# A change to a kernel

A Trainium2 kernel in raw Bass. Each change is traced through the code before it is run; then its result is given, and at the end why.

## The inputs

From the reference program:

~~~python
kernel_name = 'mk_conv_seq_d2_conv_nchw192_r2_9e36c9'
~~~

The reference program's inputs, by name, type and shape:

~~~text
x: float32 [8, 96, 64, 64]
L0_conv_plk_filter: float32 [96, 1, 17, 17]
L0_conv_bn1_gamma: float32 [96]
L0_conv_bn1_beta: float32 [96]
L0_conv_bn1_mean: float32 [96]
L0_conv_bn1_var: float32 [96]
L0_conv_pw_weight: float32 [96, 96]
L0_conv_bn2_gamma: float32 [96]
L0_conv_bn2_beta: float32 [96]
L0_conv_bn2_mean: float32 [96]
L0_conv_bn2_var: float32 [96]
L0_conv_se_w1: float32 [32, 96]
L0_conv_se_b1: float32 [32]
L0_conv_se_w2: float32 [96, 32]
L0_conv_se_b2: float32 [96]
L0_conv_gamma: float32 [1]
L1_conv_ln_g: float32 [96]
L1_conv_ln_b: float32 [96]
L1_conv_W_in: float32 [96, 384]
L1_conv_conv_w: float32 [192, 4]
L1_conv_conv_b: float32 [192]
L1_conv_W_xproj: float32 [192, 38]
L1_conv_W_dt: float32 [6, 192]
L1_conv_b_dt: float32 [192]
L1_conv_A_log: float32 [192, 16]
L1_conv_D: float32 [192]
L1_conv_W_out: float32 [192, 96]
~~~

## The kernel

This version passes the check below. Parts that the changes do not touch are left out, as marked.

~~~python
from contextlib import ExitStack
from functools import partial
import concourse.bass as bass
from concourse import mybir
F32 = mybir.dt.float32
BF16 = mybir.dt.bfloat16
ALU = mybir.AluOpType
ACT = mybir.ActivationFunctionType
AX_X = mybir.AxisListType.X
P = 128
B, C, H, W = 8, 96, 64, 64
L = H * W
BN_EPS = 1e-5
LN_EPS = 1e-5
K = 17
PAD = K // 2
XH = W // 2
SHIFTS = PAD + 1
CB = 4
BATCHES = C // CB
FCOLS = SHIFTS * 2
FROWS = 2 * K
CY, CX = 16, 4
ROWS = CY + 2 * PAD
CELLS = 2 * PAD // CX + 1
CELL = CELLS * CX
NCY = H // CY
NEAR = CELLS // 2
XC = W // CX
XP = XC + 2 * NEAR
YG = 4
NYG = CY // YG
DI = 192
HALF = DI // 2
DS = 16
DR = 6
DCONV = 4
T = 1024
SL = 512
NS = L // SL
CHUNKS = L // T
HALO = DCONV - 1
XN = T + 2 * HALO
GC = P // DS
UNITS = DI // GC
HU = UNITS // 2
QN = 32 // GC
ITERS = B * CHUNKS
EXP_LN = 6
LEAD = 8
POOL_UNITS = (2, 6, 10, 14, 18, 22)
def upper(ap):
    return ap.bitcast(BF16)[:, 1::2]
def upper3(ap):
    return ap.bitcast(BF16)[:, :, 1::2]
def wait(eng, sem, count, when=True):
    if when is True or not isinstance(when, (bool, int)) or when:
        eng.wait_ge(sem, count)
def over_slices(eng, *stages):
    most = max(lead for lead, _ in stages)
    def image(b, last=False):
        for s in range(NS):
            for lead, what in stages:
                if s + lead < NS:
                    what(b, s + lead)
                elif not last:
                    what(b + 1, s + lead - NS)
# ... lines 68 to 75 left out
def over_first(eng, *stages):
    most = max(lead for lead, _ in stages)
    for s in range(-most, NS):
        for lead, what in stages:
            if 0 <= s + lead < NS:
                what(0, s + lead)
def over_last(eng, *stages):
    most = max(lead for lead, _ in stages)
    for s in range(-most, NS):
        for lead, what in stages:
            if 0 <= s + lead < NS:
                what(s + lead)
def after(eng, sem, count):
    if not isinstance(count, int) or count > 0:
        eng.wait_ge(sem, count)
def load_exp_ln(nc):
    nc.scalar.add_instruction(mybir.InstLoadActFuncSet(name=nc.get_next_instruction_name(), act_func_set_id=EXP_LN, ins=[], outs=[]))
def convolution(nc, d, hs):
    with ExitStack() as ctx:
        def sb(name, shape, dt=F32):
            return ctx.enter_context(nc.sbuf_tensor(name, shape, dt))
        def sem(name):
            return ctx.enter_context(nc.semaphore(name))
# ... lines 99 to 114 left out
        pw = [ctx.enter_context(nc.psum_tensor(f"pw{i}", [P, SL], F32)) for i in range(2)]
        pc = [ctx.enter_context(nc.psum_tensor(f"pc{i}", [P, SL], F32)) for i in range(CB)]
# ... lines 117 to 133 left out
        NCONST = 3 + 3 + 4
        X_DMAS = 2 + 2 * 3
# ... lines 136 to 147 left out
                    def put(p, q, a, lo, n):
                        sp.dma_start(xraw[buf][p:p + n, q, :], rows[a, lo:lo + n, cols]).then_inc(x_in[buf], 16)
# ... lines 150 to 179 left out
                def take(s, buf):
                    nc.gpsimd.tensor_copy(part[buf][:, :, :], upper3(wide[:, :, bass.ds(s * (CB * CELL), CB * CELL)])).then_inc(part_ready, 1)
# ... lines 182 to 192 left out
                def evacuate_weights(s, buf, yg, batches_before):
                    bank = yg % 2
                    if batches_before is not None:
                        act.wait_ge(conv_done[buf], CB * batches_before)
                    act.wait_ge(w_ready, NYG * s + yg + 1)
                    src = pw[bank][:, 0:YG * CB * CELL].rearrange("p (y n o) -> p y n o", y=YG, o=CX)
                    to = toep[buf][:, :, yg * YG * CX:(yg + 1) * YG * CX].rearrange("p n (y o) -> p y n o", o=CX)
                    nc.scalar.copy(to, src).then_inc(w_evac[bank], 1)
# ... lines 201 to 253 left out
                def batch_norm(s, buf, loads):
                    dve.wait_ge(x_in[buf], 16 * X_DMAS * loads)
                    for c in range(CB):
                        at = s * CB + c
                        for h in range(2):
                            rows = slice(64 * h, 64 * h + 64)
                            src = xraw[buf][:, :, :].rearrange("p q (c b x) -> p q c b x", c=CB, b=B)
                            for k, cells in enumerate((slice(0, 1), slice(1, NCY - 1), slice(NCY - 1, NCY))):
                                last = nc.vector.tensor_scalar(xpad[buf][rows, c, cells, :, NEAR:NEAR + XC], src[:, cells, c, :, h::2],
                                                               scale[0:2 * ROWS, k, bass.ds(at, 1)], shift[0:2 * ROWS, k, bass.ds(at, 1)], ALU.mult, ALU.add)
                    last.then_inc(x_ready, 1)
# ... lines 265 to 273 left out
                def weights(s, buf, yg):
                    bank = yg % 2
                    if yg == 0:
                        pe.wait_ge(part_ready, s + 1)
                    pe.wait_ge(w_evac[bank], (NYG // 2) * s + yg // 2)
                    for r in range(YG):
                        for h in range(2):
                            last = nc.tensor.matmul(pw[bank][64 * h:64 * h + 64, r * CB * CELL:(r + 1) * CB * CELL],
                                                    bands[:, yg * YG + r, :, :].rearrange("p a y -> p (a y)"),
                                                    part[buf][:, h, :],
                                                    start=True, stop=True, skip_group_check=True)
                    last.then_inc(w_ready, 1)
# ... lines 286 to 305 left out
def tap_rows():
    pieces = []
    for tap in range(DCONV):
        lo = 0
        while lo < C:
            j, at = divmod(tap * C + lo, P)
            hi = min(C, lo + P - at)
            pieces.append((tap, lo, hi, j, at))
            lo = hi
    return pieces
def channel_rows():
    return [(0, 0, 0, 0, HALF), (0, HALF, 1, 0, P - HALF), (1, 0, 1, P - HALF, HALF), (1, 64, 1, P - HALF, HALF)]
# ... lines 318 to 329 left out
        for tap, lo, hi, j, at in tap_rows():
# ... lines 331 to 333 left out
        for col, at, h, lo, hi in channel_rows():
# ... lines 335 to 351 left out
def pointwise(nc, d, hs, gate, w):
    with ExitStack() as ctx:
        def sb(name, shape, dt=F32):
            return ctx.enter_context(nc.sbuf_tensor(name, shape, dt))
        def sem(name):
            return ctx.enter_context(nc.semaphore(name))
        HID = 32
        GROUPS = B * XH // 4
        GPB = GROUPS // B
# ... lines 361 to 380 left out
        pt = [ctx.enter_context(nc.psum_tensor(f"pt{i}", [P, SL], F32)) for i in range(2)]
        pp = [ctx.enter_context(nc.psum_tensor(f"pp{i}", [P, SL], F32)) for i in range(2)]
        ps = [ctx.enter_context(nc.psum_tensor(f"ps{i}", [P, SL], F32)) for i in range(2)]
# ... lines 384 to 402 left out
            def _(sp):
                for dst, src in loads:
                    sp.dma_start(dst, src).then_inc(p_in, 16)
                for b in range(B):
                    sp.wait_ge(gelu_done, GPB * (b + 1))
                    sp.dma_start(d["act_scr"][b], act_out[b % 2][:, :, :].rearrange("c y x -> c (y x)")).then_inc(g_out[b % 2], 16)
                for i in range(2):
                    sp.wait_ge(g_out[i], 16 * (B // 2))
            @block.gpsimd
            def _(pool):
                for dst, src in mixer.loads:
                    pool.dma_start(dst, src).then_inc(w_loaded, 16)
# ... lines 415 to 417 left out
                def mix(g):
                    pe.wait_ge(t_evac, g + 1)
                    if g >= 2:
                        pe.wait_ge(gelu_done, g - 1)
                    nc.tensor.matmul(pp[g % 2][0:C, :], wpw[:, :], ht[g % 2][:, :], start=True, stop=True).then_inc(mixed, 1)
# ... lines 423 to 507 left out
def normalise(nc, d, gate, w):
    RING = 8
    NX = 4
    with ExitStack() as ctx:
        def sb(name, shape, dt=F32):
            return ctx.enter_context(nc.sbuf_tensor(name, shape, dt))
        def sem(name):
            return ctx.enter_context(nc.semaphore(name))
# ... lines 516 to 528 left out
        px = [ctx.enter_context(nc.psum_tensor(f"px{i}", [P, SL], F32)) for i in range(NX)]
        pv = [ctx.enter_context(nc.psum_tensor(f"pv{i}", [P, SL], F32)) for i in range(NX)]
# ... lines 531 to 537 left out
        centred = sem("centred")
# ... lines 539 to 545 left out
        with nc.Block() as block:
# ... lines 547 to 552 left out
                def load(b, s):
                    r = s % RING
                    after(sp, added, NS * b + s - RING + 1)
                    sp.dma_start(h_in[:, r, :], d["act_scr"][b, :, s * SL:(s + 1) * SL]).then_inc(loaded[r], 16)
                    sp.dma_start(x_in[:, r, :], d["x_tok"][b, :, s * SL:(s + 1) * SL]).then_inc(loaded[r], 16)
# ... lines 558 to 570 left out
                def add(b, s):
                    r = s % RING
                    dve.wait_ge(loaded[r], 32 * (NS // RING * b + s // RING + 1))
                    after(dve, centred, NS * b + s - RING + 1)
                    nc.vector.scalar_tensor_tensor(x1[:, r, :], h_in[:, r, :], gate[:, bass.ds(b, 1)], x_in[:, r, :],
                                                   ALU.mult, ALU.add).then_inc(added, 1)
                def scale(b, s):
                    r = s % RING
                    dve.wait_ge(rs_ready, NS * b + s + 1)
                    after(dve, affine, NS * b + s - RING + 1)
                    nc.vector.scalar_tensor_tensor(xs[:, r, :], px[s % NX][0:C, :], lng[:, 0:1], rs[:, r, :],
                                                   ALU.mult, ALU.mult).then_inc(scaled, 1)
                def shift(b, s):
                    r = s % RING
                    dve.wait_ge(scaled, NS * b + s + 1)
                    after(dve, stored[r], 16 * (NS // RING * b + s // RING))
                    nc.vector.tensor_scalar(xo[:, r, :], xs[:, r, :], lng[:, 1:2], None, ALU.add).then_inc(affine, 1)
                over_first(dve, (5, add), (1, scale), (0, shift))
            @block.tensor
            def _(pe):
                pe.wait_ge(centrer_made, 1)
                def centre(b, s):
                    pe.wait_ge(added, NS * b + s + 1)
                    after(pe, scaled, NS * b + s - NX + 1)
                    nc.tensor.matmul(px[s % NX][0:C, :], centrer[:, :], x1[:, s % RING, :], start=True, stop=True).then_inc(centred, 1)
                def variance(b, s):
                    pe.wait_ge(squared, NS * b + s + 1)
                    after(pe, ln_ready, NS * b + s - NX + 1)
                    nc.tensor.matmul(pv[s % NX][0:C, :], averager[:, :], sq[:, s % RING, :], start=True, stop=True).then_inc(var_ready, 1)
                over_first(pe, (3, centre), (1, variance))
            @block.scalar
            def _(act):
                act.wait_ge(ln_set, 1)
                def square(b, s):
                    act.wait_ge(centred, NS * b + s + 1)
                    after(act, var_ready, NS * b + s - RING + 1)
                    nc.scalar.activation(sq[:, s % RING, :], px[s % NX][0:C, :], ACT.Square).then_inc(squared, 1)
                def invert(b, s):
                    r = s % RING
                    act.wait_ge(var_ready, NS * b + s + 1)
                    after(act, rs_ready, NS * b + s - RING + 1)
                    nc.scalar.activation(ln[:, r, :], pv[s % NX][0:C, :], ACT.Ln, bias=eps[:, 0:1]).then_inc(ln_ready, 1)
                    after(act, scaled, NS * b + s - RING + 1)
                    act.wait_ge(ln_ready, NS * b + s + 1)
                    nc.scalar.activation(rs[:, r, :], ln[:, r, :], ACT.Exp, scale=-0.5).then_inc(rs_ready, 1)
                def store(b, s):
                    act.wait_ge(affine, NS * b + s + 1)
                    act.dma_start(xn[b, :, HALO + s * SL:HALO + (s + 1) * SL], xo[:, s % RING, :]).then_inc(stored[s % RING], 16)
                over_first(act, (4, square), (2, invert), (0, store))
def scan(nc, d, w, gate_all):
    with ExitStack() as ctx:
        def sb(name, shape, dt=F32):
            return ctx.enter_context(nc.sbuf_tensor(name, shape, dt))
        def sem(name):
            return ctx.enter_context(nc.semaphore(name))
        def pair(name, make=None):
            return [(make or sem)(f"{name}{i}") for i in range(2)]
        DRIVE_LAG, SCAN_LAG, C_LAG = 1, 2, 3
        BY_POOL = POOL_UNITS
        POOL_QUADS = tuple(sorted({n % 8 // 2 for n in BY_POOL}))
        POOL_LEAD = 2
        NDA, NSLOT, NHR, NHC = 4, 3, 4, 6
        NBLK = SL // P
# ... lines 634 to 663 left out
        ntok = sb("ntok", [P, NBLK, C])
        squares = sb("squares", [P, NBLK, C])
        nout = sb("nout", [C, SL])
        u_ps = [ctx.enter_context(nc.psum_tensor(f"u_ps{i}", [P, 2 * SL], F32)) for i in range(NSLOT)]
        y_ps = ctx.enter_context(nc.psum_tensor("y_ps", [P, SL], F32))
        prep_ps = ctx.enter_context(nc.psum_tensor("prep_ps", [P, SL], F32))
# ... lines 670 to 683 left out
        prep_out = sem("prep_out")
# ... lines 685 to 702 left out
        y_sum = sem("y_sum")
        gated = sem("gated")
        projected = sem("projected")
        res_ready = sem("res_ready")
# ... lines 707 to 709 left out
        centred = sem("centred_first")
        tokens_out = sem("tokens_out")
        norm_step = sem("norm_step")
        tokens_scaled = sem("tokens_scaled")
        turned_back = sem("turned_back_first")
        norm_out = sem("norm_out")
        norm_stored = sem("norm_stored_first")
        CARRY_AT = 10
        SKIP_AT = 3
        NPREP = 10
        PART = (slice(0, SL), slice(SL, T), slice(T, T + SL))
        HALVES = (slice(0, T), slice(T, T + SL))
        SILU_AT = 0
        LOW_AT = 1
        DT_AT = (3, 4, 5)
        CONV_AT = ((13, 14, 14), (15, 16, 16), (17, 18, 18))
        SUM_AT = (7, 8, 9)
        U_AT = (10, 12)
        BSPLIT_AT = 5
        XN_AT = 0
        FIRST_LOAD_AT = 13
        BC_AT, B_RAW_AT, B_SPLIT_STORE_AT, STACK_AT = 4, 5, 7, 8
        B_AT = (11, 13)
        C_AT = (14, 16, 18, 20)
        DT_STORE_AT = (10, 12)
        U_STORE_AT = (12, 14)
        TAP_ROWS = tap_rows()
        NG = UNITS // 8
        SLICE_AT, Z_AT = 15, (21, 22)
        SUM_Y_AT, PROJECT_AT, RES_AT, OUT_STORE_AT = (0, 10), 11, 12, 13
        NORM_IN_AT, NORM_GATE_AT, CENTRE_AT, TOKENS_AT, SQUARE_AT, SCALE_AT = 5, 10, 12, 13, 14, 15
        TURN_AT, NORM_OUT_AT, NORM_STORE_AT = 20, 21, 22
        NORM_PASSES = 2 * (ITERS - CHUNKS)
        CHANNELS = (slice(0, SL), slice(SL, SL + SL // 2))
        SLICE_DMAS = 7
        Y_STORE_AT = tuple(8 * (g + 1) + 1 if g < NG - 1 else UNITS for g in range(NG))
        NPD = len(BY_POOL)
        NDD = UNITS - NPD
        def by_dve(n):
            return sum(1 for m in range(n) if m not in BY_POOL)
        def by_pool(n):
            return n - by_dve(n)
        def drives(n, pn):
            return NDD * pn + by_dve(n + 1)
        def pool_drives(n, pn):
            return NPD * pn + by_pool(n + 1)
        def group(n):
            return n // 8, n % 8 // 2, n % 2
        def place(n, dr):
            g = NG * dr + n // 8
            return g % 2, g // 2 + 1
        def earlier(lag, u, n, it, dr):
            if isinstance(u, int) and u < lag:
                return None
            if n >= lag:
                return u - lag, n - lag, it, dr
            return u - lag, n - lag + UNITS, it - (1 - dr), 1 - dr
        def later(lead, u, n, it, dr):
            if n + lead < UNITS:
                return u + lead, n + lead, it, dr
            return u + lead, n + lead - UNITS, it + dr, 1 - dr
        OUT_LAG = 2 * CHUNKS
        def slice_of(it):
            return it // CHUNKS - 1, (it + 1) % CHUNKS * T
        def norm_slice(it, dr):
            return it // CHUNKS + 1, it * 3 % CHUNKS * T + dr * SL
        def run(eng, *tasks):
            def ahead(kind, pn):
                for m in range(UNITS):
                    for has, what in tasks:
                        if has == kind:
                            what(m, pn, 0, pn, (False, False))
# ... lines 782 to 819 left out
        with nc.Block() as block:
            @block.sync
            def _(sp):
                def ready(*counts):
                    return [c if isinstance(c, int) else sp.snap(sp.to_reg(c)) for c in counts]
                def tokens(it, dr):
                    return it % CHUNKS * T if dr == 0 else it % CHUNKS * -T + (CHUNKS - 1) * T
                def rows_by_four(scr, g):
                    return scr[g, :, :, :].rearrange("c b t -> c (b t)").unsqueeze(1).broadcast_to([32, 4, 2 * T])
                def load_dt(u, n, it, dr):
                    pn = 2 * it + dr
                    stored, free = ready(16 * 4 * (pn + 1), u - 8)
                    if n == 0:
                        sp.wait_ge(dt_stored[0], stored)
                    if n == 16:
                        sp.wait_ge(dt_stored[1], stored)
                    wait(sp, decay_ready, free, not isinstance(u, int) or u >= 16)
                    r, _ = place(n, dr)
                    sp.dma_start(dt_rep[r][:, :, :].rearrange("p b t -> p (b t)"), rows_by_four(d["dt_scr"][dr], n // 8)).then_inc(dt_in[r], 16)
# ... lines 839 to 852 left out
                def front(u, n, it, dr):
                    if isinstance(u, int) and u == 0:
                        sp.wait_ge(u_in[0], 16)
                    if n % 8 == 3:
                        load_dt(*later(5, u, n, it, dr))
                    if n % 8 == 5:
                        load_u(*later(3, u, n, it, dr))
                def conv(m, pn, it, dr, beside):
                    if m == XN_AT:
                        counts = (16 * (pn - 1) if beside[1] else 16 * (NORM_PASSES + 1), NPREP * (pn - 1) + 3)
                        stored, done = ready(*counts)
                        it = it if isinstance(it, int) else it % ITERS
                        wait(sp, prep_done, done, not isinstance(pn, int) or pn > 0)
                        wait(sp, norm_stored, stored, not isinstance(pn, int) or pn > 1)
                        for tap, lo, hi, j, at in TAP_ROWS:
                            first = tokens(it, dr) + (tap if dr == 0 else 2 * HALO - tap)
                            sp.dma_start(xn[at:at + hi - lo, j, :], d["xn_scr"][it // CHUNKS, lo:hi, bass.ds(first, T)]).then_inc(xn_in, 16)
                def prep(m, pn, it, dr, beside):
                    first = isinstance(pn, int) and pn == 0
                    bc = d["bc_scr"][dr]
# ... lines 873 to 905 left out
                    for h in range(2):
                        if m == DT_STORE_AT[h]:
                            made, free = ready(NPREP * pn + 9 + h, UNITS * (pn - 1))
                            sp.wait_ge(prep_out, made)
                            wait(sp, decay_ready, free, not first)
                            for j in range(4):
# ... lines 912 to 929 left out
                def back(m, p, it, dr):
                    if m in Y_STORE_AT:
                        g = Y_STORE_AT.index(m)
                        made, = ready(NG * p + g + 1)
                        sp.wait_ge(y_ready, made)
                        for b in range(2):
                            for i in range(2):
                                at = 32 * (2 * b + i)
                                row = 32 * (2 * g + b)
                                sp.dma_start(d["y_scr"][dr][it // CHUNKS, row:row + 32, bass.ds(tokens(it, dr) + i * SL, SL)],
                                             y_sb[at:at + 32, :]).then_inc(y_stored, 16)
                def gate(m, k, it, dr, norming):
                    if m == SLICE_AT:
                        image, at = slice_of(it)
# ... lines 944 to 950 left out
                        for to, scr in ((y_fwd, d["y_scr"][0]), (y_bwd, d["y_scr"][1])):
                            sp.dma_start(to[:, 0:SL], scr[image, 0:P, bass.ds(at, SL)]).then_inc(slice_in, 16)
                            for s in range(2):
                                sp.dma_start(to[64 * s:64 * s + 64, SL:], scr[image, P:DI, bass.ds(at + s * (SL // 2), SL // 2)]).then_inc(slice_in, 16)
                def slice_out(m, k, it, dr, norming):
                    if m == OUT_STORE_AT:
                        image, at = slice_of(it)
                        made, = ready(k + 1)
                        sp.wait_ge(res_ready, made)
                        sp.dma_start(d["out"][image, :, bass.ds(at + dr * SL, SL)], res[:, :]).then_inc(out_stored, 16)
                def norm(m, p, it, dr, slicing):
                    if m == NORM_IN_AT:
                        image, at = norm_slice(it, dr)
                        free, = ready(p + 1)
                        sp.wait_ge(centred, free)
                        sp.dma_start(gate_now[:, :], gate_all[:, bass.ds(image, 1)]).then_inc(norm_in, 16)
                        sp.dma_start(nh[:, :], d["act_scr"][image, :, bass.ds(at, SL)]).then_inc(norm_in, 16)
                        sp.dma_start(nx[:, :], d["x_tok"][image, :, bass.ds(at, SL)]).then_inc(norm_in, 16)
                    if m == NORM_STORE_AT:
                        image, at = norm_slice(it, dr)
                        made, = ready(p + 1)
                        sp.wait_ge(norm_out, made)
                        sp.dma_start(d["xn_scr"][image, :, bass.ds(at + HALO, SL)], nout[:, :]).then_inc(norm_stored, 16)
                run(sp, ("front", front), ("prep", prep), ("conv", conv), ("back", back), ("gate", gate), ("norm", norm), ("slice", slice_out))
                LAST = 2 * ITERS
                sp.wait_ge(norm_in, 48 * NORM_PASSES)
                sp.wait_ge(norm_stored, 16 * (NORM_PASSES + 1))
                sp.wait_ge(y_stored, 16 * 4 * NG * LAST)
                sp.wait_ge(slice_in, 16 * SLICE_DMAS * (LAST - OUT_LAG + 1))
                sp.wait_ge(out_stored, 16 * (LAST - OUT_LAG))
                sp.wait_ge(xn_in, 96 * (LAST + 2))
                sp.wait_ge(b_raw_in, 16 * (LAST + 1))
# ... lines 983 to 996 left out
            def _(pe):
                def front(u, n, it, dr):
# ... lines 999 to 1007 left out
                    for i in range(2):
                        sl = slice(i * SL, (i + 1) * SL)
                        mm = nc.tensor.matmul(u_ps[nv % NSLOT][:, sl], w["spread"][:, q, :], upper(stack_b[drv][:, sl]), start=True, stop=True)
                    mm.then_inc(b_spread, 1)
                def back(m, p, it, dr):
                    if m == UNITS:
# ... lines 1014 to 1030 left out
                                at = 32 * (2 * b + i)
                                if g < 2:
                                    rows, cols, steps = slice(0, P), slice(64 * g + 32 * b, 64 * g + 32 * b + 32), PART[i]
                                else:
                                    rows, cols, steps = slice(64 * i, 64 * i + 64), slice(P + 32 * b, P + 32 * b + 32), PART[2]
                                nc.tensor.matmul(y_ps[at:at + 32, :], w["skip"][rows, cols], xa[dr][rows, steps], start=False, stop=False)
                def conv(m, pn, it, dr, beside):
                    for g, j in ((g, j) for g in range(3) for j in range(3) if CONV_AT[g][j] == m):
                        if j == 0:
                            if g == 0:
                                pe.wait_ge(xn_in, 96 * (pn + 1))
                            wait(pe, prep_out, NPREP * pn + g, not isinstance(pn, int) or pn + g > 0)
                            if g == 0 and beside[1]:
                                pe.wait_ge(tokens_out, pn - 1)
                            elif g == 0 and beside[0]:
                                pe.wait_ge(res_ready, pn - 1 - OUT_LAG)
                        if g < 2:
                            mm = nc.tensor.matmul(prep_ps[:, :], w["conv"][:, j, 0:P], xn[:, j, PART[g]], start=(j == 0), stop=(j == 2))
                        else:
                            for s in range(2):
                                mm = nc.tensor.matmul(prep_ps[64 * s:64 * s + 64, :], w["conv"][:, j, P:DI], xn[:, j, PART[s]],
                                                      start=(j == 0), stop=(j == 2))
                        if j == 2:
                            mm.then_inc(prep_done, 1)
                def prep(m, pn, it, dr, beside):
                    if m == LOW_AT:
                        pe.wait_ge(silu_done, pn + 1)
                        pe.wait_ge(prep_out, NPREP * pn + 3)
                        if beside[0]:
                            pe.wait_ge(gated, 2 * (pn - 1 - OUT_LAG) + 1)
                        for s in range(2):
                            nc.tensor.matmul(prep_ps[64 * s:64 * s + 64, :], w["low"][:, 0, :], xa[dr][:, PART[s]], start=True, stop=False)
                        for s in range(2):
                            rows = slice(64 * s, 64 * s + 64)
                            mm = nc.tensor.matmul(prep_ps[rows, :], w["low"][rows, 1, :], xa[dr][rows, PART[2]], start=False, stop=True)
                        mm.then_inc(prep_done, 1)
                    if m in DT_AT:
                        g = DT_AT.index(m)
                        pe.wait_ge(prep_out, NPREP * pn + 4 + g)
                        if g < 2:
                            rows = slice(64 * g, 64 * g + DR)
                            mm = nc.tensor.matmul(prep_ps[:, :], w["dt"][rows, 0:P], low[rows, :], start=True, stop=True)
                        else:
                            for s in range(2):
                                rows = slice(64 * s, 64 * s + DR)
                                mm = nc.tensor.matmul(prep_ps[64 * s:64 * s + 64, :], w["dt"][rows, P:DI], low[rows, :], start=True, stop=True)
                        mm.then_inc(prep_done, 1)
                    if m in SUM_AT:
                        g = SUM_AT.index(m)
                        pe.wait_ge(prep_out, NPREP * pn + 7 + g)
                        pe.wait_ge(soft_step, 2 * (2 * pn + g // 2) + 2)
                        nc.tensor.matmul(prep_ps[:, :], w["ident"][:, :], soft[:, PART[g]], start=True, stop=False)
                        nc.tensor.matmul(prep_ps[:, :], w["ident"][:, :], dt_sb[:, PART[g]], start=False, stop=True).then_inc(prep_done, 1)
                def gate(m, k, it, dr, norming):
                    if m == Z_AT[0]:
                        pe.wait_ge(slice_in, 16 * SLICE_DMAS * (k + 1))
                        if norming:
                            pe.wait_ge(norm_out, k + OUT_LAG)
                        else:
                            pe.wait_ge(prep_out, NPREP * (k + OUT_LAG + 1) + 3)
                        nc.tensor.matmul(prep_ps[:, :], w["z"][:, 0:P], xz[:, :], start=True, stop=True).then_inc(z_made, 1)
                    if m == Z_AT[1]:
                        pe.wait_ge(z_out, 2 * k + 1)
                        for s in range(2):
                            mm = nc.tensor.matmul(prep_ps[64 * s:64 * s + 64, 0:SL // 2], w["z"][:, P:DI], xz[:, s * (SL // 2):(s + 1) * (SL // 2)],
                                                  start=True, stop=True)
                        mm.then_inc(z_made, 1)
                def slice_out(m, k, it, dr, norming):
                    for h in range(2):
                        if m == SUM_Y_AT[h]:
                            if h == 0:
                                pe.wait_ge(slice_in, 16 * SLICE_DMAS * (k + 1))
                                pe.wait_ge(z_out, 2 * (k + 1))
                            else:
                                pe.wait_ge(prep_out, NPREP * (k + OUT_LAG + 2))
                            to = prep_ps[:, 0:SL // (h + 1)]
                            nc.tensor.matmul(to, w["ident"][:, :], y_fwd[:, CHANNELS[h]], start=True, stop=False)
                            nc.tensor.matmul(to, w["ident"][:, :], y_bwd[:, CHANNELS[h]], start=False, stop=True).then_inc(y_sum, 1)
                    if m == PROJECT_AT:
                        pe.wait_ge(gated, 2 * k + 2)
                        for s in range(2):
                            cols = slice(s * (SL // 2), (s + 1) * (SL // 2))
                            nc.tensor.matmul(prep_ps[0:C, cols], w["out"][:, 0, :], y_bwd[:, cols], start=True, stop=False)
                            mm = nc.tensor.matmul(prep_ps[0:C, cols], w["out"][:, 1 + s, :], y_bwd[:, SL:], start=False, stop=True)
                        mm.then_inc(projected, 1)
                def norm(m, p, it, dr, slicing):
                    if m == CENTRE_AT:
                        pe.wait_ge(norm_in, 48 * (p + 1))
                        pe.wait_ge(centrer_gated, p + 1)
                        if slicing:
                            pe.wait_ge(res_ready, p - OUT_LAG + 1)
                        else:
                            pe.wait_ge(prep_out, NPREP * (p + 2))
                        for j in range(NBLK):
                            to, tok = prep_ps[:, j * C:(j + 1) * C], slice(j * P, (j + 1) * P)
                            nc.tensor.matmul(to, nh[:, tok], gated_centrer[:, :], start=True, stop=False)
                            mm = nc.tensor.matmul(to, nx[:, tok], w["centrer"][:, :], start=False, stop=True)
                        mm.then_inc(centred, 1)
                    if m == TURN_AT:
                        pe.wait_ge(tokens_scaled, p + 1)
                        pe.wait_ge(prep_out, NPREP * (p + 2) + 3)
                        for j in range(NBLK):
                            mm = nc.tensor.matmul(prep_ps[0:C, j * P:(j + 1) * P], ntok[:, j, :], w["ident"][:, :], start=True, stop=True)
                        mm.then_inc(turned_back, 1)
                run(pe, ("front", front), ("back", back), ("prep", prep), ("slice", slice_out), ("norm", norm), ("conv", conv), ("gate", gate))
            @block.scalar
            def _(act):
                def front(u, n, it, dr):
                    g, q, b = group(n)
                    by_pool_here = n in BY_POOL
# ... lines 1141 to 1148 left out
                    to = u_ps[n % NSLOT] if by_pool_here else decay[n % NDA]
                    nc.scalar.activation(to[:, :], dt_rep[r][:, b, :], ACT.Exp, scale=w["a"][:, col:col + 1]).then_inc(decay_ready, 1)
                    if n == CARRY_AT:
                        _, _, itv, drv = earlier(CARRY_AT + 1, u, n, it, dr)
                        at = drv * UNITS + (itv % CHUNKS) // (CHUNKS - 1) * ((2 - drv) * UNITS)
                        nc.scalar.copy(carry[:, drv, :], ends[:, :, :].rearrange("p d n -> p (d n)")[:, bass.ds(at, UNITS)]).then_inc(carried, 1)
                    if (was := earlier(NDA, u, n, it, dr)) is not None:
                        v, nv, itv, drv = was
# ... lines 1157 to 1159 left out
                        act.wait_ge(scanned, v + 1)
                        nc.scalar.copy(ends[:, drv, nv:nv + 1], hring[nv % NHR][:, end:end + 1]).then_inc(kept, 1)
                def conv(m, pn, it, dr, beside):
                    for g in range(3):
                        if m == CONV_AT[g][-1] + 1:
                            wait(act, silu_done, pn, pn)
                            act.wait_ge(prep_done, NPREP * pn + g + 1)
                            nc.scalar.activation(xc[:, PART[g]], prep_ps[:, :], ACT.Identity,
                                                 bias=w["conv_b"][:, g // 2:g // 2 + 1]).then_inc(prep_out, 1)
                def prep(m, pn, it, dr, beside):
                    if m == SILU_AT:
                        wait(act, y_ready, NG * (pn - 1), pn)
                        wait(act, u_ready, 2 * (pn - 1), pn)
                        act.wait_ge(prep_out, NPREP * pn + 3)
                        nc.scalar.activation(xa[dr][:, :], xc[:, :], ACT.Silu).then_inc(silu_done, 1)
                        if beside[0]:
                            act.wait_ge(z_out, 2 * (pn - OUT_LAG))
                            nc.scalar.activation(z_sb[:, :], z_sb[:, :], ACT.Silu).then_inc(z_silu, 1)
                        load_exp_ln(nc)
                    if m == LOW_AT + 1:
                        act.wait_ge(prep_done, NPREP * pn + 4)
                        wait(act, bc_stored, 32 * pn, pn)
                        nc.scalar.copy(low[:, :], prep_ps[:, :]).then_inc(prep_out, 1)
                    if m - 1 in DT_AT:
                        g = DT_AT.index(m - 1)
                        h = g // 2
                        if g != 1:
                            wait(act, u_ready, 2 * (pn - 1) + h + 1, pn)
                            wait(act, dt_stored[h], 64 * pn, pn)
                            wait(act, u_stored[h], 64 * pn, pn)
                        act.wait_ge(prep_done, NPREP * pn + 5 + g)
                        nc.scalar.activation(soft[:, PART[g]], prep_ps[:, :], ACT.Abs, bias=w["dt_b"][:, h:h + 1])
                        nc.scalar.activation(dt_sb[:, PART[g]], prep_ps[:, :], ACT.Relu, bias=w["dt_b"][:, h:h + 1]).then_inc(prep_out, 1)
                        if g >= 1:
                            act.wait_ge(prep_out, NPREP * pn + 5 + g)
                            nc.scalar.activation(soft[:, HALVES[h]], soft[:, HALVES[h]], ACT.Exp, scale=-1.0).then_inc(soft_step, 1)
                            act.wait_ge(soft_step, 2 * (2 * pn + h) + 1)
                            nc.scalar.activation(soft[:, HALVES[h]], soft[:, HALVES[h]], ACT.Ln, bias=1.0).then_inc(soft_step, 1)
                    if m - 1 in SUM_AT:
                        g = SUM_AT.index(m - 1)
                        act.wait_ge(prep_done, NPREP * pn + 8 + g)
                        nc.scalar.copy(dt_sb[:, PART[g]], prep_ps[:, :]).then_inc(prep_out, 1)
                def back(n, p, it, dr):
                    if n == 0 or n % 8:
                        return
                    g = n // 8 - 1
                    act.wait_ge(summed, NHC + UNITS * p + n)
                    act.wait_ge(y_stored, 64 * (NG * p + g))
                    nc.scalar.copy(y_sb[:, :], y_ps[:, :]).then_inc(y_ready, 1)
                def gate(m, k, it, dr, norming):
                    if m == Z_AT[0] + 1:
                        wait(act, gated, 2 * k, k)
                        act.wait_ge(z_made, 2 * k + 1)
                        nc.scalar.copy(z_sb[:, 0:SL], prep_ps[:, :]).then_inc(z_out, 1)
                    if m == Z_AT[1] + 1:
                        act.wait_ge(z_made, 2 * k + 2)
                        nc.scalar.copy(z_sb[:, SL:], prep_ps[:, 0:SL // 2]).then_inc(z_out, 1)
                def slice_out(m, k, it, dr, norming):
                    if m == RES_AT:
                        act.wait_ge(projected, k + 1)
                        wait(act, out_stored, 16 * k, k)
                        nc.scalar.copy(res[:, :], prep_ps[0:C, :]).then_inc(res_ready, 1)
                def norm(m, p, it, dr, slicing):
                    if m == NORM_GATE_AT:
                        act.wait_ge(norm_in, 48 * (p + 1))
                        act.wait_ge(centred, p + 1)
                        nc.scalar.activation(gated_centrer[:, :], w["centrer"][:, :], ACT.Copy, scale=gate_now[:, 0:1]).then_inc(centrer_gated, 1)
                    if m == TOKENS_AT:
                        act.wait_ge(turned_back, p + 1)
                        act.wait_ge(centred, p + 2)
                        nc.scalar.copy(ntok[:, :, :], prep_ps[:, 0:NBLK * C].rearrange("p (j c) -> p j c", j=NBLK)).then_inc(tokens_out, 1)
                    if m == SQUARE_AT:
                        act.wait_ge(tokens_out, p + 1)
                        for j in range(NBLK):
                            mm = nc.scalar.activation(squares[:, j, :], ntok[:, j, :], ACT.Square, accum_out=nstat[:, 0, j:j + 1])
                        mm.then_inc(norm_step, 1)
                    if m == SCALE_AT:
                        act.wait_ge(norm_step, 3 * p + 1)
                        nc.scalar.activation(nstat[:, 1, :], nstat[:, 0, :], ACT.Ln, bias=neps[:, 0:1], scale=1.0 / C).then_inc(norm_step, 1)
                        act.wait_ge(norm_step, 3 * p + 2)
                        nc.scalar.activation(nstat[:, 2, :], nstat[:, 1, :], ACT.Exp, scale=-0.5).then_inc(norm_step, 1)
                        act.wait_ge(norm_step, 3 * p + 3)
                        for j in range(NBLK):
                            mm = nc.scalar.activation(ntok[:, j, :], ntok[:, j, :], ACT.Copy, scale=nstat[:, 2, j:j + 1])
                        mm.then_inc(tokens_scaled, 1)
                    if m == NORM_OUT_AT:
                        act.wait_ge(turned_back, p + 2)
                        act.wait_ge(norm_stored, 16 * (p + 1))
                        nc.scalar.activation(nout[:, :], prep_ps[0:C, :], ACT.Identity, bias=w["lng"][:, 1:2], scale=w["lng"][:, 0:1]).then_inc(norm_out, 1)
                act.wait_ge(zeroed, 1)
                load_exp_ln(nc)
                run(act, ("back", back), ("prep", prep), ("slice", slice_out), ("norm", norm), ("conv", conv), ("gate", gate), ("front", front))
            @block.vector
            def _(dve):
                nc.vector.memset(ends[:, 0:2, :], 0.0).then_inc(carried, 1)
                nc.vector.memset(carry[:, :, :], 0.0).then_inc(summed, NHC)
                nc.vector.memset(ends[:, 2, :], 0.0).then_inc(zeroed, 1)
                nc.vector.memset(neps[:, :], LN_EPS).then_inc(centred, 1)
                nc.vector.memset(ntok[:, 0, 0:1], 0.0).then_inc(turned_back, 1)
                nc.vector.memset(nout[:, 0:1], 0.0).then_inc(norm_stored, 16)
                dve.wait_ge(zeroed, 1)
                def drive(v, nv, itv, drv):
                    if nv in BY_POOL:
                        return
                    g, q, b = group(nv)
                    slot = u_ps[nv % NSLOT]
                    r, loads = place(nv, drv)
                    if nv % 8 == 0:
                        dve.wait_ge(u_in[r], 16 * (NG * itv + loads))
                    dve.wait_ge(b_spread, drives(nv, 2 * itv + drv))
                    nc.vector.tensor_tensor(slot[:, :], slot[:, :], u_rep[r][:, b, :], ALU.mult).then_inc(drive_ready, 1)
# ... lines 1271 to 1286 left out
                def front(u, n, it, dr):
                    if (was := earlier(DRIVE_LAG, u, n, it, dr)) is not None:
                        drive(*was)
                    if (was := earlier(SCAN_LAG, u, n, it, dr)) is not None:
                        scan_unit(*was)
                def slice_out(m, k, it, dr, norming):
                    for h in range(2):
                        if m == SUM_Y_AT[h]:
                            dve.wait_ge(y_sum, 2 * k + h + 1)
                            if h == 0:
                                dve.wait_ge(z_silu, k + 1)
                            nc.vector.tensor_tensor(y_bwd[:, CHANNELS[h]], prep_ps[:, 0:SL // (h + 1)], z_sb[:, CHANNELS[h]], ALU.mult).then_inc(gated, 1)
                run(dve, ("front", front), ("slice", slice_out))
            @block.gpsimd
            def _(pool):
                def drive(v, nv, itv, drv):
                    if nv not in BY_POOL:
                        return
                    g, q, b = group(nv)
                    r, loads = place(nv, drv)
                    k = by_pool(nv)
                    pool.wait_ge(u_in[r], 16 * (NG * itv + loads))
                    pool.wait_ge(b_in[q], 16 * (2 * itv + drv + 1))
                    was = BY_POOL[k - 2] if k >= 2 else [m for m in BY_POOL if by_pool(m) % 2 == k][-1] - UNITS
                    wait(pool, scanned, v - (nv - was) + 1, not isinstance(v, int) or v >= nv - was)
                    nc.gpsimd.tensor_tensor(drive_p[k % 2][:, :], u_rep[r][:, b, :], b_rep[q][:, :], ALU.mult).then_inc(pool_drive, 1)
                def front(u, n, it, dr):
                    drive(*later(POOL_LEAD, u, n, it, dr))
                    if (was := earlier(C_LAG, u, n, it, dr)) is None:
                        return
                    v, nv, itv, drv = was
                    q = group(nv)[1]
                    if nv < 8 and nv % 2 == 0:
                        pool.wait_ge(c_in[q], 16 * (2 * itv + drv + 1))
                    pool.wait_ge(scanned, v + 1)
                    pool.wait_ge(summed, v + 1)
                    nc.gpsimd.tensor_tensor(hc[nv % NHC][:, :], hring[nv % NHR][:, :], c_rep[q][:, :],
                                            ALU.mult).then_inc(c_applied, 1)
                def prep(m, pn, it, dr, beside):
                    for h in range(2):
                        if m == U_AT[h]:
                            pool.wait_ge(prep_out, NPREP * pn + 9 + h)
                            pool.wait_ge(silu_done, pn + 1)
                            nc.gpsimd.tensor_tensor(soft[:, HALVES[h]], dt_sb[:, HALVES[h]], xa[dr][:, HALVES[h]], ALU.mult).then_inc(u_ready, 1)
                    if m == BSPLIT_AT:
                        pool.wait_ge(b_raw_in, 16 * (pn + 1))
                        nc.gpsimd.tensor_tensor(b3[:, 1, :], b3[:, 0, :], upper(b3[:, 0, :]), ALU.subtract).then_inc(b_split, 1)
                        pool.wait_ge(b_split, 2 * pn + 1)
                        nc.gpsimd.tensor_tensor(b3[:, 2, :], b3[:, 1, :], upper(b3[:, 1, :]), ALU.subtract).then_inc(b_split, 1)
                run(pool, ("front", front), ("prep", prep))
def output(nc, d):
    with ExitStack() as ctx:
        def sb(name, shape, dt=F32):
            return ctx.enter_context(nc.sbuf_tensor("last_" + name, shape, dt))
        def sem(name):
            return ctx.enter_context(nc.semaphore("last_" + name))
        R = 4
        NO = 4
# ... lines 1345 to 1353 left out
        pz = [ctx.enter_context(nc.psum_tensor(f"pz{i}", [P, 2 * SL], F32)) for i in range(2)]
        po = [ctx.enter_context(nc.psum_tensor(f"po{i}", [P, SL], F32)) for i in range(NO)]
# ... lines 1356 to 1358 left out
        y_sum = sem("y_sum")
        z_made = sem("z_made")
        z_silu = sem("z_silu")
        gated = sem("gated")
        projected = sem("projected")
        res_ready = sem("res_ready")
# ... lines 1365 to 1369 left out
                def load(s):
                    r = s % R
                    after(sp, y_sum, s - R + 1)
                    after(sp, z_made, s - R + 1)
                    sl = slice(s * SL, (s + 1) * SL)
                    for t, src in ((yf, d["y_scr"][0]), (yb, d["y_scr"][1])):
                        sp.dma_start(t[:, r, :, :], src[B - 1, :, sl].rearrange("(h c) t -> c h t", h=2)).then_inc(o_loaded[r], 16)
                    sp.dma_start(xz[:, r, :], d["xn_scr"][B - 1, :, HALO + s * SL:HALO + (s + 1) * SL]).then_inc(o_loaded[r], 16)
# ... lines 1378 to 1381 left out
            def _(pool):
                def add(s):
                    r = s % R
                    pool.wait_ge(o_loaded[r], 48 * (s // R + 1))
                    after(pool, gated, s - R + 1)
                    nc.gpsimd.tensor_tensor(ys[:, r, :, :], yf[:, r, :, :], yb[:, r, :, :], ALU.add).then_inc(y_sum, 1)
                over_last(pool, (0, add))
# ... lines 1389 to 1391 left out
                def make_z(s):
                    pe.wait_ge(o_loaded[s % R], 48 * (s // R + 1))
                    after(pe, z_silu, s - 1)
                    for h in range(2):
                        last = nc.tensor.matmul(pz[s % 2][0:HALF, h * SL:(h + 1) * SL], w_z[:, h * HALF:(h + 1) * HALF],
                                                xz[:, s % R, :], start=True, stop=True)
                    last.then_inc(z_made, 1)
                def project(s):
                    pe.wait_ge(gated, s + 1)
                    after(pe, res_ready, s - NO + 1)
                    for h in range(2):
                        last = nc.tensor.matmul(po[s % NO][0:C, :], w_out[:, h, :], yg[:, s % R, h, :], start=(h == 0), stop=(h == 1))
                    last.then_inc(projected, 1)
# ... lines 1405 to 1407 left out
                def gate(s):
                    act.wait_ge(z_made, s + 1)
                    after(act, gated, s - R + 1)
                    nc.scalar.activation(sz[:, s % R, :, :].rearrange("p h t -> p (h t)"), pz[s % 2][0:HALF, :], ACT.Silu).then_inc(z_silu, 1)
                def store(s):
                    r = s % R
                    act.wait_ge(projected, s + 1)
                    after(act, o_stored[r], 16 * (s // R))
                    nc.scalar.copy(res[:, r, :], po[s % NO][0:C, :]).then_inc(res_ready, 1)
                    act.wait_ge(res_ready, s + 1)
                    act.dma_start(d["out"][B - 1, :, s * SL:(s + 1) * SL], res[:, r, :]).then_inc(o_stored[r], 16)
                over_last(act, (3, gate), (0, store))
            @block.vector
            def _(dve):
                def multiply(s):
                    r = s % R
                    dve.wait_ge(y_sum, s + 1)
                    dve.wait_ge(z_silu, s + 1)
                    after(dve, projected, s - R + 1)
                    nc.vector.tensor_tensor(yg[:, r, :, :], ys[:, r, :, :], sz[:, r, :, :], ALU.mult).then_inc(gated, 1)
                over_last(dve, (0, multiply))
def mixer_weights(nc, ctx):
    shapes = {"conv": ([P, 3, DI], F32), "z": ([C, DI], F32), "out": ([P, 3, C], F32), "ident": ([P, P], F32), "low": ([P, 2, 64], F32), "dt": ([64 + DR, DI], F32),
              "a": ([P, UNITS], F32),
              "spread": ([3 * DS, QN, P], BF16), "gather": ([P, 32], F32),
              "conv_b": ([P, 2], F32), "dt_b": ([P, 2], F32), "skip": ([P, DI], F32),
              "centrer": ([C, C], F32), "lng": ([C, 2], F32)}
    return {n: ctx.enter_context(nc.sbuf_tensor("w_" + n, s, t)) for n, (s, t) in shapes.items()}
def vision_mixer_kernel(nc, d):
    d["act_scr"] = nc.dram_tensor("act_scr", [B, C, L], F32, kind="Internal").ap()
    d["xn_scr"] = nc.dram_tensor("xn_scr", [B, C, L + 2 * HALO], F32, kind="Internal").ap()
    d["y_scr"] = [nc.dram_tensor(f"y_scr{i}", [B, DI, L], F32, kind="Internal").ap() for i in range(2)]
    d["dt_scr"] = [nc.dram_tensor(f"dt_scr{i}", [DI // 64, 32, 2, T], F32, kind="Internal").ap() for i in range(2)]
    d["u_scr"] = [nc.dram_tensor(f"u_scr{i}", [DI // 64, 32, 2, T], F32, kind="Internal").ap() for i in range(2)]
    d["split_scr"] = [nc.dram_tensor(f"split_scr{i}", [3, P, P], F32, kind="Internal").ap() for i in range(2)]
    d["bc_scr"] = [nc.dram_tensor(f"bc_scr{i}", [2 * DS, T], F32, kind="Internal").ap() for i in range(2)]
    with ExitStack() as ctx:
        w = mixer_weights(nc, ctx)
        with nc.sbuf_tensor("gate", [C, B], F32) as gate:
            with nc.sbuf_tensor("hs", [P, C * B * XH], F32) as hs:
# ... lines 1448 to 1506 left out
def kernel(**inputs):
# ... lines 1508 to 1512 left out
    for name, a in layout({k: np.asarray(v) for k, v in inputs.items()}).items():
        arrays["in_" + name] = a
        drams[name] = nc.dram_tensor("in_" + name, a.shape, mybir.dt.from_np(a.dtype), kind="ExternalInput").ap()
    drams["out"] = nc.dram_tensor("out", (B, C, L), F32, kind="ExternalOutput").ap()
# ... lines 1517 to 1520 left out
~~~

## The check

Each version is built for the chip and then run in the instruction-level simulator with its race detector on. The run must end, and the outputs must be finite and agree with the reference within bounds. A version can fail by a data race, a semaphore race, a deadlock, NaN or inf, wrong values, a read of memory that it has not written, or a refusal by the build. The simulator fills memory that was never written with NaN and refuses most reads of bytes that still belong to an earlier tile.

## Change 1, to the kernel above

~~~diff
--- before.py
+++ after.py
@@ -722,7 +722,7 @@
         SILU_AT = 0
         LOW_AT = 1
         DT_AT = (3, 4, 5)
-        CONV_AT = ((13, 14, 14), (15, 16, 16), (17, 18, 18))
+        CONV_AT = ((14, 14, 15), (16, 16, 17), (18, 18, 19))
         SUM_AT = (7, 8, 9)
         U_AT = (10, 12)
         BSPLIT_AT = 5
@@ -736,9 +736,10 @@
         TAP_ROWS = tap_rows()
         NG = UNITS // 8
         SLICE_AT, Z_AT = 15, (21, 22)
-        SUM_Y_AT, PROJECT_AT, RES_AT, OUT_STORE_AT = (0, 10), 11, 12, 13
-        NORM_IN_AT, NORM_GATE_AT, CENTRE_AT, TOKENS_AT, SQUARE_AT, SCALE_AT = 5, 10, 12, 13, 14, 15
+        SUM_Y_AT, PROJECT_AT, RES_AT, OUT_STORE_AT = (0, 10), 13, 14, 15
+        NORM_IN_AT, NORM_GATE_AT, CENTRE_AT, TOKENS_AT, SQUARE_AT, SCALE_AT = 5, 10, 11, 12, 13, 14
         TURN_AT, NORM_OUT_AT, NORM_STORE_AT = 20, 21, 22
+        CENTRED_AT = (SL // 2, 0)
         NORM_PASSES = 2 * (ITERS - CHUNKS)
         CHANNELS = (slice(0, SL), slice(SL, SL + SL // 2))
         SLICE_DMAS = 7
@@ -1040,10 +1041,10 @@
                             if g == 0:
                                 pe.wait_ge(xn_in, 96 * (pn + 1))
                             wait(pe, prep_out, NPREP * pn + g, not isinstance(pn, int) or pn + g > 0)
-                            if g == 0 and beside[1]:
+                            if g == 0 and beside[0]:
+                                pe.wait_ge(res_ready, pn - 1 - OUT_LAG)
+                            elif g == 0 and beside[1]:
                                 pe.wait_ge(tokens_out, pn - 1)
-                            elif g == 0 and beside[0]:
-                                pe.wait_ge(res_ready, pn - 1 - OUT_LAG)
                         if g < 2:
                             mm = nc.tensor.matmul(prep_ps[:, :], w["conv"][:, j, 0:P], xn[:, j, PART[g]], start=(j == 0), stop=(j == 2))
                         else:
@@ -1108,6 +1109,8 @@
                             nc.tensor.matmul(to, w["ident"][:, :], y_bwd[:, CHANNELS[h]], start=False, stop=True).then_inc(y_sum, 1)
                     if m == PROJECT_AT:
                         pe.wait_ge(gated, 2 * k + 2)
+                        if norming:
+                            pe.wait_ge(tokens_out, k + OUT_LAG + 1)
                         for s in range(2):
                             cols = slice(s * (SL // 2), (s + 1) * (SL // 2))
                             nc.tensor.matmul(prep_ps[0:C, cols], w["out"][:, 0, :], y_bwd[:, cols], start=True, stop=False)
@@ -1117,12 +1120,12 @@
                     if m == CENTRE_AT:
                         pe.wait_ge(norm_in, 48 * (p + 1))
                         pe.wait_ge(centrer_gated, p + 1)
-                        if slicing:
-                            pe.wait_ge(res_ready, p - OUT_LAG + 1)
-                        else:
-                            pe.wait_ge(prep_out, NPREP * (p + 2))
+                        pe.wait_ge(prep_out, NPREP * (p + 2))
                         for j in range(NBLK):
-                            to, tok = prep_ps[:, j * C:(j + 1) * C], slice(j * P, (j + 1) * P)
+                            if j == 2 and slicing:
+                                pe.wait_ge(gated, 2 * (p - OUT_LAG) + 2)
+                            at = CENTRED_AT[j // 2] + j % 2 * C
+                            to, tok = prep_ps[:, at:at + C], slice(j * P, (j + 1) * P)
                             nc.tensor.matmul(to, nh[:, tok], gated_centrer[:, :], start=True, stop=False)
                             mm = nc.tensor.matmul(to, nx[:, tok], w["centrer"][:, :], start=False, stop=True)
                         mm.then_inc(centred, 1)
@@ -1227,7 +1230,10 @@
                     if m == TOKENS_AT:
                         act.wait_ge(turned_back, p + 1)
                         act.wait_ge(centred, p + 2)
-                        nc.scalar.copy(ntok[:, :, :], prep_ps[:, 0:NBLK * C].rearrange("p (j c) -> p j c", j=NBLK)).then_inc(tokens_out, 1)
+                        for k in range(2):
+                            mm = nc.scalar.copy(ntok[:, 2 * k:2 * k + 2, :].rearrange("p j c -> p (j c)"),
+                                                prep_ps[:, CENTRED_AT[k]:CENTRED_AT[k] + 2 * C])
+                        mm.then_inc(tokens_out, 1)
                     if m == SQUARE_AT:
                         act.wait_ge(tokens_out, p + 1)
                         for j in range(NBLK):
~~~

### Trace

1. The diff, hunk by hunk.
 - `CONV_AT` becomes `((14,14,15),(16,16,17),(18,18,19))`. This moves PE conv matmuls into `prep_ps` and the ACT copies that follow them.
 - `PROJECT_AT, RES_AT, OUT_STORE_AT` become 13, 14, 15. `CENTRE_AT, TOKENS_AT, SQUARE_AT, SCALE_AT` become 11 to 14. `CENTRED_AT = (256, 0)` is new.
 - Conv's first wait prefers `res_ready` over `tokens_out`.
 - The projection gains a wait on `tokens_out` when `norming`.
 - The centring waits on `prep_out` always. It waits on `gated` only at `j == 2`, and its columns in `prep_ps` move.
 - The token copy becomes two ACT copies, with one increment of `tokens_out`.

2. Conv positions. ACT evacuates at `CONV_AT[g][-1] + 1`, which gives 16, 18 and 20. PE group 1 starts at 16 and waits for `prep_out >= NPREP*pn + 1`, which ACT's step 16 produces from PE's step 15. Group 2 starts at 18 and needs ACT's step 18, itself fed by PE's step 17. `TURN_AT` is 20 and waits for `NPREP*(p+2)+3`, given by ACT's step 20 from PE's step 19. On ACT `NORM_OUT_AT` is 21, after that. No cycle appears, and each producer precedes its consumer.

3. Who holds `prep_ps` in a pass with both tasks? The shape is `[P, SL]` F32: 512 columns, 2 KiB, exactly one bank. Let p be the pass and k = p - OUT_LAG, where `OUT_LAG = 2*CHUNKS = 8`. For p = 8, k = 0. The new PE order is: y sum at 10, centring at 11, projection at 13, conv at 14.

4. Counts for p = 8, k = 0.
 - The centring waits for `prep_out >= 10*10 = 100`. The y sum at step 10 waits for `NPREP*(k+OUT_LAG+2) = 100`, the same value.
 - The wait at `j == 2` is `gated >= 2*(8-8)+2 = 2`, matching the projection's `2*k+2 = 2`.
 - The projection waits for `tokens_out >= 0+8+1 = 9`; TOKENS of pass 8 makes the ninth increment.
 - Conv prepares pn = p+2 = 10 and waits for `res_ready >= 10-1-8 = 1`, the increment of slice 0.
 For p = 9, k = 1 all of these advance consistently: 110, 4, 10, 2. In the tail without norming, the projection needs only `gated`, and conv still waits for `res_ready`. In the early passes without slicing, conv falls to `tokens_out >= pn-1 = p+1`. The counts agree.

5. Does a deadlock follow from the new order? The centring's second half needs DVE's multiply at step 10, fed by PE's `y_sum` at step 10. ACT's TOKENS at 12 needs `centred >= p+2` from PE's step 11; the semaphore starts with one DVE increment, so p+2 is right. PE's 13 needs ACT's 12, ACT's RES at 14 needs PE's 13, and SP's store at 15 needs ACT's 14. SP's slice loads at 15 come before that store, and PE's steps 10 to 14 take nothing from them in the same pass. Part of the gate code (lines 944 to 950) is left out; the printed lines show no cycle.

6. Columns and operands. The centring writes j=0 to 256..351, j=1 to 352..447, j=2 to 0..95, j=3 to 96..191. All lie inside the bank. ACT copies 256..447 into `ntok[:, 0:2, :]` and 0..191 into `ntok[:, 2:4, :]`: 192 columns each, in the right token order. Only the second copy increments; the Trainium skill's page "PSUM — Partial Sum Buffer" states that the ScalarE queue is strict FIFO, so the second follows the first. Values and shapes hold.

7. Does `start=True` of the centring damage the y sum? The page named above states that a first matmul clears the written-bits of the whole bank but not its data, and that matmuls complete in program order. The y-sum group has ended on PE before the centring begins, so its data stays. Each centring pair also closes before the next one opens.

8. Does the first half of the centring overlap DVE's read of the y sum? At step 10 PE issues the h = 1 group into `prep_ps[:, 0:256]` with `.then_inc(y_sum, 1)`. DVE then waits for `y_sum >= 2*k+2` and runs `nc.vector.tensor_tensor(y_bwd[:, CHANNELS[h]], prep_ps[:, 0:SL // (h + 1)], ...)`, reading columns 0..255 on all 128 partitions. At step 11 PE writes columns 256..447 on all 128 partitions for j = 0 and 1. The bytes are disjoint, but bank and quadrants are the same.

9. Which waits stand before j = 0?
 - `norm_in` comes from the DMAs at step 5.
 - `centrer_gated` comes from ACT at step 10, which waits for `norm_in` and `centred >= p+1` of the previous pass.
 - `prep_out` reaches 100 by ACT's last SUM copy, already required before the y sum.
 None depends on the h = 1 multiply's `gated` increment of this slice. The `gated` wait stands inside `if j == 2 and slicing`, after four matmuls have been issued. Before the change, `res_ready` covered the whole centring, and that count implies `projected`, which implies `gated`.

10. Could another PE wait between steps 10 and 11 order it? PE runs front and back of step 11 first, and lines 999 to 1007 and 1014 to 1030 are partly left out. No printed line there waits for `gated`. An indirect order through a later DVE result is not shown. On DVE, `scan_unit` of unit 16 (lag 2) belongs to front at step 10, ahead of the multiply, so a slot freed by it would give no order.

11. Consequence. For p = 8 the multiply begins when `y_sum` reaches 2, and PE may begin j = 0 at that same moment. The PSUM page says that a TensorE write with a VectorE read on one bank and quadrant collides even at disjoint columns, and that waits must guard by bank. This is a bank conflict that nothing printed orders.

12. Other pairs. TOKENS reads the bank while PE is held at the projection by `tokens_out`. RES reads while conv is held by `res_ready`. With slicing absent, the preceding holder is prep, closed by `prep_out`. These are ordered by completion semaphores.

13. Weighing. Counts, columns, token order and liveness agree. The one fault is the early half of the centring writing the bank that DVE is still reading, in every pass that both slices and normalises. The forecast is a data race of the PSUM bank kind; the remaining doubt lies in the front lines left out and in whether the detector orders by bank.

Verdict before the run: it fails with a data race (chance of passing: 22 in 100).

### Result

The version failed with a data race.

~~~text
PsumBankConflict: PSUM bank conflict (core 0): DVE READ(prep_ps) and the earlier PE WRITE(prep_ps) both use PSUM bank 7, partitions 0-31, and nothing orders them: the earlier instruction is PE instruction #3292 and engine DVE is only synchronized with PE instructions through #3281.
Prior Instruction I-6130 :  PE Matmult out=[dt.float32@prep_ps_set+352:[[512, 128], [1, 96]]] in=[dt.float32@gated_centrer_set:[[96, 96], [1, 96]], dt.float32@nh_set+128:[[512, 96], [1, 128]]] start_tensor_calc=True stop_tensor_calc=False tile_size=(128, 128) tile_position=(0, 0) 
Current Instruction I-10744 : DVE TensorTensor wait:S[y_sum]>=R[DVE_tmp_10741] out=[dt.float32@y_bwd_set+512:[[768, 128], [1, 256]]] in=[dt.float32@prep_ps_set:[[512, 128], [1, 256]], dt.float32@z_sb_set+512:[[768, 128], [1, 256]]] op=AluOpType.mult  update:S[gated]++1
~~~

## Trying a fix

Steps 8 to 11 found it. PE #3292 (I-6130) writes from column 352, so it is j = 1. DVE I-10744, with y_sum and z_sb+512, is the h = 1 multiply, synchronized with PE only through #3281. The `gated` wait must precede j = 0; disjoint columns do not help.

~~~diff
--- before.py
+++ after.py
@@ -1122,7 +1122,7 @@
                         pe.wait_ge(centrer_gated, p + 1)
                         pe.wait_ge(prep_out, NPREP * (p + 2))
+                        if slicing:
+                            pe.wait_ge(gated, 2 * (p - OUT_LAG) + 2)
                         for j in range(NBLK):
-                            if j == 2 and slicing:
-                                pe.wait_ge(gated, 2 * (p - OUT_LAG) + 2)
                             at = CENTRED_AT[j // 2] + j % 2 * C
                             to, tok = prep_ps[:, at:at + C], slice(j * P, (j + 1) * P)
~~~

Every centring matmul now follows the completion of both multiplies of its slice, so no PE write can meet that DVE read. The count is the projection's own `2*k + 2` and needs only DVE's step 10, so no cycle appears. The projection still waits for `tokens_out`, and conv for `res_ready`. The remaining risk is a wait in a left-out line that was tuned to the old step numbers, or a second fault hidden behind the first. Chance of passing: 88 in 100.

The patched version passed the check.

The run confirms that one `gated` wait ahead of j = 0 closes the race, and that the new positions and counts neither deadlock nor hide a second reported fault; the patched version was not run on a chip. The patch cures the fault. It gives up the overlap of j = 0 and 1 with DVE's multiply, so the `CENTRED_AT` columns no longer buy an early start. The early centring and later projection stay.

## Why change 1 failed

The deciding rule is the one on the Trainium skill's page "PSUM — Partial Sum Buffer": guard PSUM by bank × quadrant, not by address.

Before the change these lines were protected by `pe.wait_ge(res_ready, p - OUT_LAG + 1)`, which stood ahead of the whole centring.

The hazard exists on the chip too: the page gives this pairing as raising `PSUM_COLLISION` even at disjoint columns, with colliding reads mostly wrong. This kernel on a chip: not run.

The trace in hindsight. Steps 8, 9 and 11 decided it: disjoint columns in one bank, the waits before j = 0, and the `gated` wait that comes too late. The message confirms the pair and settles the doubt about whether the detector orders by bank.

Recounted from the code: 100, 2, 9 and 1 for p = 8; 110, 4, 10 and 2 for p = 9; the columns 256..351, 352..447, 0..95 and 96..191. All hold.

Step 10 rested partly on left-out front and back lines; the message shows that no order came from there. Step 5 argued the absence of a cycle with gate lines left out. The patched version keeps the same positions, waits for `gated` even earlier, and ran to its end, so no deadlock lay hidden behind the race.

To carry over. When a change splits a PSUM bank by columns so that TensorE can start writing earlier, check that every earlier VectorE or ScalarE access to that bank and quadrant is waited for before the first matmul that writes there, not only before the one that reuses the columns.
